# A change to a kernel

A Trainium2 kernel in raw Bass. Each change is traced through the code before it is run; then its result is given, and at the end why.

## The inputs

From the reference program:

~~~python
kernel_name = 'mk_decoder_postln_d4_seqx_r8_efa6a5'
~~~

The reference program's inputs, by name, type and shape:

~~~text
x: float32 [8, 256, 128]
ctx_1024: float32 [8, 64, 128]
mask_BxS2_ik0: int32 [8, 64]
mask_BxS2_bf1: bool [8, 64]
L0_attn_Wq: float32 [128, 128]
L0_attn_Wk: float32 [128, 128]
L0_attn_Wv: float32 [128, 128]
L0_attn_W_G: float32 [128, 128]
L0_attn_W_O: float32 [128, 128]
L0_xattn_Wq: float32 [128, 128]
L0_xattn_bq: float32 [128]
L0_xattn_Wk: float32 [128, 128]
L0_xattn_bk: float32 [128]
L0_xattn_Wv: float32 [128, 128]
L0_xattn_bv: float32 [128]
L0_xattn_Wo: float32 [128, 128]
L0_xattn_bo: float32 [128]
L0_ffn_Wr: float32 [128, 8]
L0_ffn_br: float32 [8]
L0_ffn_W1: float32 [8, 128, 512]
L0_ffn_b1: float32 [8, 512]
L0_ffn_W2: float32 [8, 512, 128]
L0_ffn_b2: float32 [8, 128]
L1_attn_Wq: float32 [128, 128]
L1_attn_bq: float32 [128]
L1_attn_Wk: float32 [128, 128]
L1_attn_bk: float32 [128]
L1_attn_Wv: float32 [128, 128]
L1_attn_bv: float32 [128]
L1_attn_W1: float32 [128, 128]
L1_attn_b1: float32 [128]
L1_attn_W2: float32 [512, 128]
L1_attn_b2: float32 [512]
L1_attn_W3: float32 [128, 512]
L1_attn_b3: float32 [128]
L1_xattn_key_matrix: float32 [128, 128]
L1_xattn_value_matrix: float32 [128, 128]
L1_ffn_Wr: float32 [128, 8]
L1_ffn_br: float32 [8]
L1_ffn_W1: float32 [8, 128, 256]
L1_ffn_b1: float32 [8, 256]
L1_ffn_W2: float32 [8, 256, 128]
L1_ffn_b2: float32 [8, 128]
L2_attn_Wq: float32 [128, 128]
L2_attn_Wk: float32 [128, 128]
L2_attn_Wv: float32 [128, 128]
L2_xattn_Wq: float32 [128, 128]
L2_xattn_bq: float32 [128]
L2_xattn_Wk: float32 [128, 128]
L2_xattn_bk: float32 [128]
L2_xattn_Wv: float32 [128, 128]
L2_xattn_bv: float32 [128]
L2_xattn_Wo: float32 [128, 128]
L2_xattn_bo: float32 [128]
L2_ffn_base_w: float32 [128, 128]
L2_ffn_base_b: float32 [128]
L2_ffn_gate_w: float32 [10, 128]
L2_ffn_lora_A: float32 [8, 16, 128]
L2_ffn_lora_B: float32 [8, 128, 16]
L3_attn_w_qkv: float32 [128, 3072]
L3_attn_w_out: float32 [1024, 128]
L3_attn_b_out: float32 [128]
L3_attn_ln_gamma: float32 [128]
L3_attn_ln_beta: float32 [128]
L3_xattn_Wq: float32 [128, 128]
L3_xattn_bq: float32 [128]
L3_xattn_Wk: float32 [128, 128]
L3_xattn_bk: float32 [128]
L3_xattn_Wv: float32 [128, 128]
L3_xattn_bv: float32 [128]
L3_xattn_Wo: float32 [128, 128]
L3_xattn_bo: float32 [128]
L3_ffn_weight: float32 [128, 128]
L3_ffn_gamma: float32 [128]
L3_ffn_beta: float32 [128]
~~~

## The kernel

This version passes the check below. Parts that the changes do not touch are left out, as marked.

~~~python
import numpy as np
import concourse.bass as bass
from concourse import mybir
from contextlib import ExitStack
ALU = mybir.AluOpType
ACT = mybir.ActivationFunctionType
AX = mybir.AxisListType
F32 = mybir.dt.float32
BF16 = mybir.dt.bfloat16
I32 = mybir.dt.int32
U32 = mybir.dt.uint32
U8 = mybir.dt.uint8
B, S, D, SK = 8, 256, 128, 64
P = 128
CB = 2
CHUNKS = B // CB
T = CB * S
CH = 512
LOADS = 7
LIVE = 4
# ... lines 21 to 26 stand in the diff
         "spm": 4632, "x2": 6852, "lora": 1360, "big": 10760, "x3": 6852, "last": 6604}
CHAIN = [stage for stage, slots in STAGE_SLOTS.items() for _ in range(slots)]
# ... lines 29 to 35 left out
def turns(text):
    done, order = [0] * CHUNKS, []
# ... lines 38 to 106 left out
R_AT, R_TOTAL = spots(ROWS)
GAMMA = [1.0 - 2.0 ** (-5.0 - h) for h in range(8)]
RET_ORDER = [0, 2, 1, 3, 4, 6, 5, 7]
def bf16_parts(value):
    parts = []
# ... lines 112 to 122 left out
        self.next, self.place, self.uses, self.last, self.open = 0, {}, [0] * 8, [None] * 8, set()
    def take(self, pe, name, n=1):
        k = self.next
        while k + n > 8 or any(self.last[j] in self.open for j in range(k, k + n)):
            k = 0 if k + n > 8 else k + 1
        self.next = (k + n) % 8
        for old in {self.last[j] for j in range(k, k + n)} - {None}:
            first, count = self.place[old][0], self.place[old][2]
            pe.wait_ge(self.read_[first], count)
        self.uses[k] += 1
        self.place[name] = (k, n, self.uses[k])
        self.open.add(name)
        for j in range(k, k + n):
            self.last[j] = name
        return self.view(name)
    def view(self, name):
        k, n, _ = self.place[name]
        return self.banks[:, k] if n == 1 else self.banks[:, k:k + n]
    def filled(self, name):
        self.open.discard(name)
        return self.full[self.place[name][0]]
    def made(self, name):
        k, _, count = self.place[name]
        return self.full[k], count
# ... lines 147 to 151 left out
        self.eng, self.step_sem, self.step_name, self.psum, self.sig = eng, step_sem, step_name, psum, sig
        self.count, self.last = count, (step_sem, 0)
    def _next(self, sem, name):
        self.count[name] = self.count.get(name, 0) + 1
        self.last = (sem, self.count[name])
        return sem
    def step(self):
        return self._next(self.step_sem, self.step_name)
    def flag(self, name):
        return self._next(self.sig(name), name)
    def read(self, product):
        self.last = self.psum.copied(product)
        return self.last[0]
    def own(self):
        return self.last
def decoder(nc, x, ctx_t, ctx_d, keep0, keep3, weights, bcols, rows, b2s, out):
    ctx = ExitStack()
    with ctx:
        sb = lambda n, s, d=F32: ctx.enter_context(nc.sbuf_tensor(n, s, d))
        sem = lambda n: ctx.enter_context(nc.semaphore(n))
# ... lines 172 to 174 left out
        small_loaded, consts_made, x_stored = sem("small_loaded"), sem("consts_made"), sem("x_stored")
        setup_step, heads_made = sem("setup_step"), sem("heads_made")
# ... lines 177 to 181 left out
        def sig(name):
            if name not in signals:
                signals[name] = sem(name)
            return signals[name]
        psum = Psum(ctx.enter_context(nc.psum_tensor("banks", [P, 8, CH], F32)), bank_full, bank_read)
# ... lines 187 to 191 left out
        RW = sb("RW", [P, R_TOTAL])
        row = lambda n: RW[:, R_AT[n][0]:R_AT[n][0] + R_AT[n][1]]
        B2 = sb("B2", [8, 2, D])
        ident = sb("ident", [P, P])
        ident16 = sb("ident16", [P, P], BF16)
        ones16 = sb("ones16", [P, P], BF16)
# ... lines 198 to 200 left out
        decay = sb("decay", [P, 8, S])
# ... lines 202 to 204 left out
        shift_parts = sb("shift_parts", [P, 2, 2, 4, 32], BF16)
        head_shifts = {n: sb(f"head_shifts_{n}", [P, 2, 2, 4, 32], BF16) for n in ("x0", "x2", "x3")}
# ... lines 207 to 214 left out
        XALL = sb("XALL", [P, B * S // P, D])
        ABSMAX = sb("ABSMAX", [P, B * S // P])
# ... lines 217 to 222 stand in the diff
        CD = sb("CD", [P, B, 2 * SK])
        KEEP0 = sb("KEEP0", [P, B, SK], I32)
# ... lines 225 to 228 left out
        mv = sb("mv", [P, 16, 2])
        var = sb("var", [P, 16])
        rstd = sb("rstd", [P, 16])
# ... lines 232 to 251 left out
        def bc(ap, axis, n):
            a = ap.unsqueeze(axis)
            shape = list(a.shape)
            shape[axis] = n
            return a.broadcast_to(shape)
# ... lines 257 to 267 left out
        def setup_sp(sp):
# ... lines 269 to 289 left out
            load_group(sp, 6)
            for i in range(2, CHUNKS):
# ... lines 292 to 332 stand in the diff
                                    ALU.add).then_inc(heads_made, 1)
            eye = ident[:].rearrange("p (j n i) -> p j n i", j=4, i=4)
            nc.vector.tensor_reduce(shift_rows[:], eye[:, :, 0:3].rearrange("p j n i -> p i j n"), AX.XY,
# ... lines 336 to 363 stand in the diff
        tiles_of = lambda i: slice(4 * i, 4 * i + 4)
        V, A, G, PE = nc.vector, nc.scalar, nc.gpsimd, nc.tensor
        def idle(n):
            for _ in range(n):
                yield
        def norm_stats(dve, i, src, name, eps):
            dve.eng.wait_ge(*dve.own())
            for t in range(4):
                V.bn_stats(st[:, 4 * i + t, :], src[:, t, :]).then_inc(dve.step(), 1)
            dve.eng.wait_ge(*dve.own())
            for t in range(4):
                V.bn_aggr(mv[:, 4 * i + t, :], st[:, 4 * i + t, :]).then_inc(dve.step(), 1)
            dve.eng.wait_ge(*dve.own())
            V.tensor_scalar(var[:, tiles_of(i)], mv[:, tiles_of(i), 1], eps, None, ALU.add)\
                .then_inc(dve.flag(name + ".var"), 1)
        def norm_rstd(pool, i, name):
            pool.eng.wait_ge(sig(name + ".var"), i + 1)
            G.tensor_tensor(rstd[:, tiles_of(i)], var[:, tiles_of(i)], minus_half[:, 0:4], ALU.pow)\
                .then_inc(pool.flag(name + ".rstd"), 1)
        def norm_shift(pool, i, name):
            pool.eng.wait_ge(*pool.own())
            G.tensor_tensor(shift[:, tiles_of(i)], mean[:, tiles_of(i)], rstd[:, tiles_of(i)], ALU.mult)\
                .then_inc(pool.flag(name + ".offset"), 1)
# ... lines 387 to 402 stand in the diff
                    dve.eng.wait_ge(sig(L + ".xb"), i + 1)
                    base = XB[:, slot(i)]
                dve.eng.wait_ge(*psum.made(f"{product}{i}"))
                ps = psum.view(f"{product}{i}")
                V.tensor_tensor(R[:, i], ps.rearrange("p (t d) -> p t d", t=4), base, ALU.add)\
                    .then_inc(dve.read(f"{product}{i}"), 1)
            norm_stats(dve, i, R[:, i], L, EPS)
        def end_norm_act(act, L, i):
            act.eng.wait_ge(sig(L + ".offset"), i + 1)
# ... lines 412 to 425 stand in the diff
            act.eng.wait_ge(*psum.made(f"{L}.xT{i}"))
# ... lines 427 to 433 stand in the diff
        def project_out_pe(pe, name, src_t, w, i):
# ... lines 435 to 439 left out
        def turn_pe(pe, name, src, i):
            v = psum.take(pe, f"{name}T{i}")
            for t in range(4):
                ins = PE.transpose(v[:, tile(t)], src[:, t, :], ident[:])
            ins.then_inc(psum.filled(f"{name}T{i}"), 1)
        def move_act(act, product, dst):
            act.eng.wait_ge(*psum.made(product))
            A.copy(dst, psum.view(product)).then_inc(act.read(product), 1)
# ... lines 448 to 456 left out
        def end_slots_dve(dve, L, i, product=None, base=None):
# ... lines 458 to 480 left out
        ret_at = [Ret(i) for i in range(CHUNKS)]
        def ret_pe(pe, i):
# ... lines 483 to 485 left out
            for t in range(4):
                ins = PE.transpose(v[:, tile(t)], xc(i)[:, t, :], ident[:])
            ins.then_inc(psum.filled(f"in.xT{i}"), 1)
            yield
# ... lines 490 to 496 stand in the diff
            for half in range(2):
# ... lines 498 to 519 left out
            def values(m):
                b, half = divmod(m, 2)
                if half == 0:
                    psum.take(pe, f"ret.pv{i}.{b}")
                    pe.wait_ge(*psum.copied(f"ret.vg{i}{b}"))
                v = psum.view(f"ret.pv{i}.{b}")
                pe.wait_ge(*psum.copied(f"ret.s{i}.{2 * m + 1}"))
                for key_block in range(2):
                    for h in range(4):
                        at = 16 * (4 * half + h)
                        sd = ret.SD[:, (2 * m + h % 2) % 4, h // 2]
                        values_of = ret.VG[:, 2 * b + key_block, at:at + 32]
                        if key_block == 0:
                            PE.matmul(v[32 * h:32 * h + 32, half * S:half * S + S], values_of, sd[:, 0:256],
                                      start=True, stop=True)
                        else:
                            ins = PE.matmul(v[32 * h:32 * h + 32, half * S + 128:half * S + S], values_of, sd[:, 256:384],
                                            start=False, stop=True, skip_group_check=True)
                if half == 0:
                    ins.then_inc(sig("ret.half"), 1)
                else:
                    ins.then_inc(psum.filled(f"ret.pv{i}.{b}"), 1)
# ... lines 542 to 562 left out
        def ret_act(act, i):
# ... lines 564 to 571 left out
            A.activation(ret.SG, ret.VG[:, :, D:2 * D], ACT.Exp, scale=-1.0).then_inc(act.flag("ret.gexp"), 1)
# ... lines 573 to 583 left out
        def ret_dve(dve, i):
            ret = ret_at[i]
            yield
            yield
# ... lines 588 to 594 stand in the diff
                        m = k // 2 - 2
                        dve.eng.wait_ge(*((sig("ret.half"), CB * i + m // 2 + 1) if m % 2 == 0
                                          else psum.made(f"ret.pv{i}.{m // 2}")))
                    d = decay[:, 2 * (k % 4):2 * (k % 4) + 2, :]
# ... lines 599 to 611 left out
            V.tensor_tensor(y, y, bc(ret.rs, 2, 16), ALU.mult).then_inc(dve.step(), 1)
            dve.eng.wait_ge(*dve.own())
            dve.eng.wait_ge(sig("ret.silu"), i + 1)
            V.tensor_tensor(R[:, i], R[:, i], ret.SG, ALU.mult).then_inc(dve.flag("ret.y"), 1)
            yield
            yield from end_slots_dve(dve, "ret", i, "ret.y.out", xc(i))
        def ret_center_dve(dve, i, b):
# ... lines 619 to 625 left out
            V.tensor_reduce(m, v, AX.X, ALU.add).then_inc(dve.step(), 1)
# ... lines 627 to 629 left out
            V.tensor_tensor(y, v, bc(m, 2, 16), ALU.subtract).then_inc(dve.read(f"ret.o{i}.{b}"), 1)
# ... lines 631 to 660 left out
        tern, tern_neg, tern_w = (R[:, CHUNKS - 1, k] for k in range(3))
# ... lines 662 to 665 left out
        def tern_parts_dve(dve):
# ... lines 667 to 677 left out
            V.tensor_copy(tern16[:], tern).then_inc(dve.flag("tern.w16"), 1)
            V.tensor_tensor(tern_w, tern, w, ALU.mult).then_inc(dve.step(), 1)
            V.tensor_reduce(tern_row_sums[:, 1:2], tern, AX.X, ALU.add, apply_absolute_value=True).then_inc(dve.step(), 1)
            dve.eng.wait_ge(*dve.own())
            V.tensor_reduce(tern_row_sums[:, 0:1], tern_w, AX.X, ALU.add).then_inc(dve.flag("tern.parts"), 1)
        def tern_scale_dve(dve):
            dve.eng.wait_ge(sig("tern.totals"), 1)
# ... lines 685 to 689 left out
        class Cross:
# ... lines 691 to 709 left out
                self.fillr = a(CB, SK, dt=BF16)
            def w(self, n):
# ... lines 712 to 718 stand in the diff
                else:
                    pe.wait_ge(small_loaded, 64)
# ... lines 721 to 727 left out
                x_t_ready(pe, self.before, i)
                v = psum.take(pe, f"{L}.q{i}")
                PE.matmul(v, self.w("Wq"), XT[:, slot(i)], start=True, stop=True).then_inc(psum.filled(f"{L}.q{i}"), 1)
# ... lines 731 to 820 left out
            def act(self, act, i):
# ... lines 822 to 834 left out
                yield
# ... lines 836 to 842 stand in the diff
                L = self.L
                act.eng.wait_ge(*psum.made(f"{L}.hT{i}.{b}"))
                A.copy(self.HL[:, b], psum.view(f"{L}.hT{i}.{b}").bitcast(BF16)[:, 0:S])\
                    .then_inc(act.read(f"{L}.hT{i}.{b}"), 1)
            def exp_act(self, act, i, b):
                L = self.L
                bias = 0.0 if self.keep is None else self.fillc[:, b:b + 1]
                if self.keep is not None and b == 0:
                    act.eng.wait_ge(sig(L + ".fill"), i + 1)
                for pair in range(2):
                    act.eng.wait_ge(*psum.made(f"{L}.s{i}.{b}.{pair}"))
                    A.activation(self.E[:, b, 4 * pair:4 * pair + 4].rearrange("p n q -> p (n q)"),
                                 psum.view(f"{L}.s{i}.{b}.{pair}").rearrange("p j x -> p (j x)"), ACT.Exp,
                                 bias=bias).then_inc(act.read(f"{L}.s{i}.{b}.{pair}"), 1)
# ... lines 857 to 860 left out
            def dve(self, dve, i):
# ... lines 862 to 881 left out
                if L == "x0" and i == 0:
                    tern_scale_dve(dve)
                yield
                if not self.last:
                    yield from end_slots_dve(dve, L, i, f"{L}.o.out", "xb")
                else:
# ... lines 888 to 909 stand in the diff
                dve.eng.wait_ge(*dve.own())
                batches = slice(CB * i, CB * i + CB)
                dve.eng.wait_ge(small_loaded, 64)
                if self.keep is not None:
                    dve.eng.wait_ge(loaded, LOADS * 16)
                    V.tensor_scalar(self.keepf, self.keep[:, batches], 0.0, None, ALU.not_equal).then_inc(dve.step(), 1)
                    V.tensor_scalar(self.keepcf, self.keepc[:, batches], 0.0, None, ALU.not_equal).then_inc(dve.step(), 1)
                    dve.eng.wait_ge(*dve.own())
                    V.tensor_scalar(self.fillc, self.keepcf, 1.0, self.fill, ALU.subtract, ALU.mult).then_inc(dve.step(), 1)
                    col = 0 if self.fill == 1e9 else 1
                    V.tensor_scalar(self.fillr, self.keepf, 1.0, fills[:, col:col + 1],
                                    ALU.subtract, ALU.mult).then_inc(dve.flag(L + ".fill"), 1)
# ... lines 922 to 937 left out
                bias = bc(row(self.p + "_bv").rearrange("p (a j w) -> p a j w", j=2, w=8), 1, CB)
# ... lines 939 to 942 left out
            def maxima_dve(self, dve, i, b):
# ... lines 944 to 950 left out
                parts = [self.shifts[:, b, :, :, 4 * p:4 * p + 4].rearrange("p t j i -> p j t i")
# ... lines 952 to 955 left out
                if self.parts == 3:
                    V.tensor_tensor(self.rest, self.mx, parts[0], ALU.subtract).then_inc(dve.step(), 1)
                    dve.eng.wait_ge(*dve.own())
                    V.tensor_copy(parts[1], self.rest).then_inc(dve.step(), 1)
                    dve.eng.wait_ge(*dve.own())
                    V.tensor_tensor(parts[2], self.rest, parts[1], ALU.subtract).then_inc(dve.flag(L + ".shift"), 1)
                else:
                    V.tensor_tensor(parts[1], self.mx, parts[0], ALU.subtract).then_inc(dve.flag(L + ".shift"), 1)
# ... lines 964 to 974 left out
            def pool(self, pool, i):
# ... lines 976 to 981 left out
                add_bias_pool(pool, L, self.before, self.p + "_bo", i)
                yield
                yield
                if L == "x0" and i == 0:
                    pool.eng.wait_ge(sig("tern.rows"), 1)
                    G.partition_all_reduce(tern_total, tern_row, P, bass.bass_isa.ReduceOp.add)\
                        .then_inc(pool.flag("tern.total"), 1)
                yield
                yield
                if L == "x0" and i == 0:
                    pool.eng.wait_ge(sig("tern.parts"), 1)
# ... lines 993 to 1007 stand in the diff
                yield
        class Moe:
            def __init__(self, i, L, prefix, before, J, b2, top2):
                self.L, self.p, self.before, self.J, self.b2, self.top2 = L, prefix, before, J, b2, top2
# ... lines 1012 to 1096 left out
            def hidden_act(self, act, i, e):
                for j in range(self.J):
                    if self.act_share(j):
                        act.eng.wait_ge(*psum.made(f"{self.L}.h{i}.{e}.{j}"))
                        self.hidden_free(act.eng, i, e)
                        A.activation(self.HT[:, e % 2, j], psum.view(f"{self.L}.h{i}.{e}.{j}"), ACT.Relu,
                                     bias=bcol(self.p + "_b1", e * self.J + j))\
# ... lines 1104 to 1280 left out
        def cos_act(act, i):
# ... lines 1282 to 1298 left out
            for b in range(CB):
# ... lines 1300 to 1302 left out
                for t in range(2):
                    k = 2 * b + t
                    ins = A.activation(cos.PR[:, k], v[:, t * S:t * S + S], ACT.Exp, bias=cos.nb[:, k:k + 1],
                                       scale=cos.rn[:, k, 0:1], accum_out=cos.sm[:, k:k + 1])
# ... lines 1307 to 1331 left out
        def cos_dve(dve, i):
            cos = cos_at[i]
            bias = RW[:, R_AT["L1_attn_bq"][0]:R_AT["L1_attn_bq"][0] + 384]
# ... lines 1335 to 1562 left out
        def sort_dve(dve, i, first, last):
            spm = spm_at[i]
            rows_of = lambda a, w: a.rearrange("p t (n w) -> p (t n) w", w=w)
            for j in range(first, last):
                k, d = SORT_STEPS[j]
                src = (spm.SA, spm.SB)[(j - 1) % 2] if j else spm.Z
# ... lines 1569 to 1689 left out
        def big_pe(pe, i):
# ... lines 1691 to 1738 left out
            def values(n):
                for pair in range(2):
                    pe.wait_ge(*psum.copied(f"big.e{i}.{n}.{pair}"))
                pe.wait_ge(*psum.copied(f"big.v{i}.{n}"))
                if n % 8 == 0:
                    psum.take(pe, f"big.sum{i}.{n // 8}")
                v = psum.view(f"big.sum{i}.{n // 8}")
                for kt in range(2):
                    for h in range(4):
                        ins = PE.matmul(v[32 * h:32 * h + 32, 0:S], group_column[:, n % 8].rearrange("p a c -> p (a c)"),
                                        big.E[:, n % 2, h, kt, :], start=n % 8 == 0 and kt == 0,
                                        stop=n % 8 == 7 and kt == 1, skip_group_check=True)
                if n % 8 == 7:
                    ins.then_inc(psum.filled(f"big.sum{i}.{n // 8}"), 1)
                v = psum.take(pe, f"big.o{i}.{n}")
                for kt in range(2):
                    for h in range(4):
                        ins = PE.matmul(v[32 * h:32 * h + 32, 0:S], big.VV[:, n % 4, kt, 32 * h:32 * h + 32],
                                        big.E[:, n % 2, h, kt, :], start=kt == 0, stop=kt == 1)
                ins.then_inc(psum.filled(f"big.o{i}.{n}"), 1)
# ... lines 1759 to 1805 left out
        def big_act(act, i):
# ... lines 1807 to 1838 left out
            for n in range(GROUPS + 1):
                if n + 2 < GROUPS:
                    copies(n + 2)
                if n < GROUPS:
                    for pair in range(2):
# ... lines 1844 to 1846 left out
                        A.activation(big.E[:, n % 2, 2 * pair:2 * pair + 2].rearrange("p a b q -> p a (b q)"),
                                     psum.view(f"big.e{i}.{n}.{pair}"), ACT.Exp,
                                     scale=32 ** -0.5).then_inc(act.read(f"big.e{i}.{n}.{pair}"), 1)
# ... lines 1850 to 1857 left out
        def big_dve(dve, i):
            big = big_at[i]
            def maxima(n):
# ... lines 1861 to 1872 left out
                V.tensor_tensor(shift_parts[:, n % 2, :, :, 1], mx, shift_parts[:, n % 2, :, :, 0],
                                ALU.subtract).then_inc(dve.flag("big.shift"), 1)
# ... lines 1875 to 1889 left out
            def bias(b):
# ... lines 1891 to 1898 left out
            for n in range(GROUPS + 1):
# ... lines 1900 to 1905 left out
                if n == 11:
                    bias(0)
                yield
# ... lines 1909 to 1927 stand in the diff
            yield from end_slots_pool(pool, "big", i)
        x0 = [Cross(i, "x0", "L0_xattn", "ret", 0, KEEP0, KEEPC0, 1e9) for i in range(CHUNKS)]
        moe0 = [Moe(i, "moe0", "L0_ffn", "x0", 4, 0, True) for i in range(CHUNKS)]
        moe1 = [Moe(i, "moe1", "L1_ffn", "one", 2, 1, False) for i in range(CHUNKS)]
        x2 = [Cross(i, "x2", "L2_xattn", "spm", 5, None, None, 0.0) for i in range(CHUNKS)]
        x3 = [Cross(i, "x3", "L3_xattn", "big", 6, KEEP3, KEEPC3, 1e8, last=True) for i in range(CHUNKS)]
# ... lines 1934 to 1936 left out
        STAGES = {"ret": (ret_pe, ret_act, ret_dve, ret_pool), "x0": of_chunk(x0),
# ... lines 1938 to 1950 left out
        class last:
            a = Carve(None, "last")
            amax, scale, inv, f = a(1), a(1), a(1), a(1)
            Q16 = a(CHUNKS, 4, D, dt=BF16)
            QT = a(CHUNKS, 4 * P, dt=BF16)
# ... lines 1956 to 1986 stand in the diff
            V.tensor_tensor(last.f, tern_delta, last.scale, ALU.mult).then_inc(dve.step(), 1)
            for c in range(CHUNKS):
                q = XB[:, slot(c)]
# ... lines 1990 to 2001 stand in the diff
                norm_stats(dve, c, last.RR[:, c], "last", EPS)
            c = CHUNKS - 1
            dve.eng.wait_ge(sig("last.rstd"), c + 1)
            for t in range(2):
                k = 4 * c + t
                ins = V.tensor_scalar(last.OUT[:, c, t], last.RR[:, c, t], mv[:, k, 0:1], rstd[:, k:k + 1],
                                      ALU.subtract, ALU.mult)
                if t:
                    ins.then_inc(dve.flag("last.half"), 1)
# ... lines 2011 to 2020 stand in the diff
                    t += 0 if c < CHUNKS - 1 else 2
                    k = 4 * c + t
                    ins = A.activation(last.OUT[:, c, t], last.RR[:, c, t], ACT.Identity, bias=shift[:, k:k + 1],
                                       scale=rstd[:, k:k + 1])
# ... lines 2025 to 2030 left out
            return [Own(eng, sem, f"step {k}", psum, sig, count) for k, sem in enumerate(steps)]
# ... lines 2032 to 2038 stand in the diff
            def _(eng):
# ... lines 2040 to 2044 left out
            def _(eng):
                setup_dve(eng)
                dve = owns(eng, dve_step)
                run(2, lambda i: dve[i])
                last_dve(dve[CHUNKS - 1])
# ... lines 2050 to 2056 stand in the diff
            @block.sync
            def _(sp):
                setup_sp(sp)
                live = {}
                for i, stage in ORDER:
                    if stage in ("moe0", "moe1"):
                        if (i, stage) not in live:
                            live[i, stage] = {"moe0": moe0, "moe1": moe1}[stage][i].sp(sp, i)
                        next(live[i, stage], None)
                for c in range(CHUNKS):
# ... lines 2067 to 2070 left out
                sp.wait_ge(x_stored, 16 * CHUNKS)
# ... lines 2072 to 2123 left out
~~~

## The check

Each version is built for the chip and then run in the instruction-level simulator with its race detector on. The run must end, and the outputs must be finite and agree with the reference within bounds. A version can fail by a data race, a semaphore race, a deadlock, NaN or inf, wrong values, a read of memory that it has not written, or a refusal by the build. The simulator fills memory that was never written with NaN and refuses most reads of bytes that still belong to an earlier tile.

## Change 1, to the kernel above

~~~diff
--- before.py
+++ after.py
@@ -21,6 +21,8 @@
 RING = 3
 OUTS = 12
 EPS = 1e-5
+ROUND = 1.5 * 2.0 ** 23
+ENDS = ["ret", "x0", "moe0", "cos", "one", "moe1", "spm", "x2", "lora", "big"]
 STAGE_SLOTS = {"ret": 15, "x0": 10, "moe0": 11, "cos": 10, "one": 4, "moe1": 11, "spm": 16, "x2": 10, "lora": 5,
                "big": 24, "x3": 11}
 WORDS = {"ret": 7008, "x0": 6852, "moe0": 4836, "cos": 4764, "one": 1160, "moe1": 2788,
@@ -217,6 +219,7 @@
         tern16 = sb("tern16", [P, D], BF16)
         tern_sums = sb("tern_sums", [P, 8])
         rstd_fin = sb("rstd_fin", [P, 16])
+        minus_round = sb("minus_round", [P, 1])
         R = sb("R", [P, CHUNKS, 4, D])
         XB = sb("XB", [P, LIVE, 4, D])
         XT = sb("XT", [P, LIVE, T])
@@ -292,41 +295,43 @@
                 sp.dma_start(XALL[:, 4 * i:4 * i + 4], x[:, 4 * i:4 * i + 4]).then_inc(x_loaded[i], 16)
         def setup_pool(pool):
             pool.memset(ident[:], 0.0).then_inc(setup_step, 1)
+            pool.memset(ones16[:], 1.0).then_inc(setup_step, 1)
+            pool.wait_ge(setup_step, 2)
+            pool.affine_select(ident[:], ident[:], pattern=[[-1, P]], compare_op=ALU.not_equal, fill=1.0,
+                               base=0, channel_multiplier=1).then_inc(setup_step, 1)
+            for h in range(8):
+                pool.iota(decay[:, h, :], [[1, S]], base=0, channel_multiplier=-1,
+                          allow_small_or_imprecise_dtypes=True).then_inc(setup_step, 1)
             pool.memset(head_of8[:], 1.0).then_inc(setup_step, 1)
             pool.memset(head_of16[:], 0.0).then_inc(setup_step, 1)
-            pool.memset(shift_parts[:], 0.0).then_inc(setup_step, 1)
-            for parts in head_shifts.values():
-                pool.memset(parts[:], 0.0).then_inc(setup_step, 1)
             pool.memset(minus_half[:], -0.5).then_inc(setup_step, 1)
+            pool.memset(minus_round[:], -ROUND).then_inc(setup_step, 1)
             pool.memset(zeros[:], 0.0).then_inc(setup_step, 1)
             pool.iota(expert[:], [[1, 8]], base=0, channel_multiplier=0,
                       allow_small_or_imprecise_dtypes=True).then_inc(setup_step, 1)
-            for h in range(8):
-                pool.iota(decay[:, h, :], [[1, S]], base=0, channel_multiplier=-1,
-                          allow_small_or_imprecise_dtypes=True).then_inc(setup_step, 1)
-            pool.memset(ones16[:], 1.0).then_inc(setup_step, 1)
-            pool.wait_ge(setup_step, 19)
-            pool.affine_select(ident[:], ident[:], pattern=[[-1, P]], compare_op=ALU.not_equal, fill=1.0,
-                               base=0, channel_multiplier=1).then_inc(setup_step, 1)
-            pool.wait_ge(setup_step, 20)
+            pool.wait_ge(setup_step, 12)
             pool.affine_select(head_of8[:], head_of8[:], pattern=[[-8, 16]], compare_op=ALU.is_ge, fill=0.0,
                                base=0, channel_multiplier=1).then_inc(setup_step, 1)
-            pool.wait_ge(setup_step, 21)
+            pool.wait_ge(setup_step, 18)
             pool.affine_select(head_of8[:], head_of8[:], pattern=[[8, 16]], compare_op=ALU.is_ge, fill=0.0,
                                base=7, channel_multiplier=-1).then_inc(setup_step, 1)
-            pool.tensor_copy(ident16[:], ident[:]).then_inc(setup_step, 1)
-            pool.wait_ge(consts_made, 8)
             for h in range(8):
+                pool.wait_ge(consts_made, h + 1)
                 pool.affine_select(decay[:, h, :], decay[:, h, :], pattern=[[1, S]], compare_op=ALU.is_ge,
                                    fill=0.0, base=0, channel_multiplier=-1).then_inc(setup_step, 1)
-            pool.wait_ge(setup_step, 31)
+            pool.wait_ge(setup_step, 27)
         def setup_act(act):
-            act.wait_ge(setup_step, 18)
             for h in range(8):
+                act.wait_ge(setup_step, 4 + h)
                 nc.scalar.activation(decay[:, h, :], decay[:, h, :], ACT.Exp,
                                      scale=float(np.log(GAMMA[RET_ORDER[h]]))).then_inc(consts_made, 1)
         def setup_dve(dve):
-            dve.wait_ge(setup_step, 23)
+            nc.vector.memset(shift_parts[:], 0.0).then_inc(heads_made, 1)
+            for parts in head_shifts.values():
+                nc.vector.memset(parts[:], 0.0).then_inc(heads_made, 1)
+            dve.wait_ge(setup_step, 3)
+            nc.vector.tensor_copy(ident16[:], ident[:]).then_inc(heads_made, 1)
+            dve.wait_ge(setup_step, 19)
             nc.vector.tensor_reduce(head_of16[:], head_of8[:].rearrange("p (h b) -> p h b", b=2), AX.X,
                                     ALU.add).then_inc(heads_made, 1)
             nc.vector.tensor_reduce(head_in_group[:], head_of8[:].rearrange("p (j i) -> p i j", i=4), AX.X,
@@ -336,28 +341,28 @@
                                     ALU.add).then_inc(heads_made, 1)
             nc.vector.tensor_reduce(fill_rows[:], eye[:, :, 0, 0:3].rearrange("p j i -> p i j"), AX.X,
                                     ALU.add).then_inc(heads_made, 1)
-            dve.wait_ge(heads_made, 4)
+            dve.wait_ge(heads_made, 9)
             nc.vector.tensor_copy(pick_heads[:].rearrange("p a h k -> p (a h) k"),
                                   bc(shift_rows[:], 2, SK)).then_inc(heads_made, 1)
             for col, value in enumerate((1e9, 1e8)):
                 fill, (high, middle, low) = fills[:, col:col + 1], bf16_parts(value)
                 nc.vector.tensor_scalar(fill, fill_rows[:, 0:1], high, None, ALU.mult).then_inc(heads_made, 1)
-                dve.wait_ge(heads_made, 6 + 3 * col)
+                dve.wait_ge(heads_made, 11 + 3 * col)
                 nc.vector.scalar_tensor_tensor(fill, fill_rows[:, 1:2], middle, fill, ALU.mult,
                                                ALU.add).then_inc(heads_made, 1)
-                dve.wait_ge(heads_made, 7 + 3 * col)
+                dve.wait_ge(heads_made, 12 + 3 * col)
                 nc.vector.scalar_tensor_tensor(fill, fill_rows[:, 2:3], low, fill, ALU.mult,
                                                ALU.add).then_inc(heads_made, 1)
-            dve.wait_ge(heads_made, 5)
+            dve.wait_ge(heads_made, 10)
             nc.vector.tensor_reduce(odd_even[:], head_of16[:].rearrange("p (h b) -> p b h", b=2), AX.X,
                                     ALU.add).then_inc(heads_made, 1)
             nc.vector.tensor_tensor(group_column[:], bc(bc(expert[:], 2, 4), 3, 8), bc(bc(expert[:], 1, 4), 1, 8),
                                     ALU.is_equal).then_inc(heads_made, 1)
             nc.vector.tensor_reduce(group_row[:], ident[:].rearrange("p (h c) -> p c h", h=4)[:, 0:8], AX.X,
                                     ALU.add).then_inc(heads_made, 1)
-            dve.wait_ge(heads_made, 14)
+            dve.wait_ge(heads_made, 19)
             nc.vector.tensor_copy(spread_group[:], bc(group_row[:], 2, 32)).then_inc(heads_made, 1)
-            dve.wait_ge(heads_made, 15)
+            dve.wait_ge(heads_made, 20)
         def xc(i):
             return XALL[:, 4 * i:4 * i + 4]
         slot = lambda i: i % LIVE
@@ -387,16 +392,11 @@
         def norm_mean(pool, i, name):
             pool.eng.wait_ge(sig(name + ".var"), i + 1)
             G.tensor_scalar(mean[:, tiles_of(i)], mv[:, tiles_of(i), 0], -1.0, None, ALU.mult).then_inc(pool.step(), 1)
-        def norm_apply(dve, i, src, dst, name, ready=None):
-            dve.eng.wait_ge(sig(name + ".rstd"), i + 1)
+        def scale_rows(dve, i, rows_, gamma, dst=None):
             for t in range(4):
                 k = 4 * i + t
-                ins = V.tensor_scalar(dst[:, t, :], src[:, t, :], mv[:, k, 0:1], rstd[:, k:k + 1],
-                                      ALU.subtract, ALU.mult)
-                if t == 3 and ready:
-                    ins.then_inc(dve.flag(ready), 1)
-                else:
-                    ins.then_inc(dve.step(), 1)
+                V.scalar_tensor_tensor((rows_ if dst is None else dst)[:, t], rows_[:, t], mv[:, k, 0:1], row(gamma),
+                                       ALU.subtract, ALU.mult).then_inc(dve.step(), 1)
         def end_sum_dve(dve, L, i, product=None, base=None):
             if product:
                 if base == "xb":
@@ -412,14 +412,15 @@
             for t in range(4):
                 k = 4 * i + t
                 ins = A.activation(xc(i)[:, t], R[:, i, t], ACT.Identity, bias=shift[:, k:k + 1], scale=rstd[:, k:k + 1])
-                if t == 3:
+                if t % 2:
                     ins.then_inc(act.flag(L + ".x"), 1)
                 else:
                     ins.then_inc(act.step(), 1)
         def end_pe(pe, L, i):
-            pe.wait_ge(sig(L + ".x"), i + 1)
             v = psum.take(pe, f"{L}.xT{i}")
             for t in range(4):
+                if t % 2 == 0:
+                    pe.wait_ge(sig(L + ".x"), 2 * i + 1 + t // 2)
                 ins = PE.transpose(v[:, tile(t)], xc(i)[:, t, :], ident[:])
             ins.then_inc(psum.filled(f"{L}.xT{i}"), 1)
         def end_act(act, L, i):
@@ -427,7 +428,7 @@
             A.copy(XT[:, slot(i)], psum.view(f"{L}.xT{i}")).then_inc(act.read(f"{L}.xT{i}"), 1)
         def add_bias_pool(pool, L, before, bias, i):
             pool.eng.wait_ge(small_loaded, 64)
-            pool.eng.wait_ge(sig(before + ".x"), i + 1)
+            pool.eng.wait_ge(sig(before + ".x"), 2 * i + 2)
             G.tensor_tensor(XB[:, slot(i)], xc(i), bc(row(bias), 1, 4), ALU.add).then_inc(pool.flag(L + ".xb"), 1)
         def x_t_ready(pe, before, i):
             pe.wait_ge(*psum.copied(f"{before}.xT{i}"))
@@ -490,7 +491,7 @@
             pe.wait_ge(w_loaded[0], 16)
             x_t_ready(pe, "in", i)
             x_t = XT[:, slot(i)]
-            for n, w in (("q", "L0_attn_Wq"), ("k", "L0_attn_Wk")):
+            for n, w in (("k", "L0_attn_Wk"), ("q", "L0_attn_Wq")):
                 v = psum.take(pe, f"ret.{n}{i}")
                 PE.matmul(v, W(w), x_t, start=True, stop=True).then_inc(psum.filled(f"ret.{n}{i}"), 1)
             w0 = S_AT["L0_attn_Wv"][0]
@@ -588,7 +589,7 @@
             for k in range(PAIRS + 2):
                 if k < PAIRS:
                     if i == 0 and k == 0:
-                        dve.eng.wait_ge(setup_step, 31)
+                        dve.eng.wait_ge(setup_step, 27)
                     dve.eng.wait_ge(*psum.made(f"ret.s{i}.{k}"))
                     v = psum.view(f"ret.s{i}.{k}")
                     if k >= 4:
@@ -712,7 +713,7 @@
                 return W(f"{self.p}_{n}")
             def pe(self, pe, i):
                 L = self.L
-                pe.wait_ge(heads_made, 15)
+                pe.wait_ge(heads_made, 20)
                 pe.wait_ge(loaded, LOADS * 16)
                 if self.group:
                     pe.wait_ge(w_loaded[self.group], 16)
@@ -836,7 +837,10 @@
                 move_act(act, f"{L}.oT{i}", self.OT)
                 yield
                 if self.last:
-                    yield from idle(3)
+                    yield
+                    yield
+                    end_norm_act(act, L, i)
+                    yield
                 else:
                     yield from end_slots_act(act, L, i)
             def shift_act(self, act, i, b):
@@ -888,22 +892,19 @@
                     end_sum_dve(dve, L, i, f"{L}.o.out", "xb")
                     V.tensor_scalar(rstd_fin[:, tiles_of(i)], mv[:, tiles_of(i), 1], 1.0 + EPS, EPS * EPS, ALU.mult, ALU.add)\
                         .then_inc(dve.flag("fin.var"), 1)
+                    y = XB[:, slot(i)]
+                    scale_rows(dve, i, R[:, i], "L3_ffn_gamma", y)
                     yield
-                    y = XB[:, slot(i)]
                     dve.eng.wait_ge(sig("fin.rstd"), i + 1)
+                    dve.eng.wait_ge(*dve.own())
                     for t in range(4):
                         k = 4 * i + t
-                        V.tensor_scalar(y[:, t], R[:, i, t], mv[:, k, 0:1], rstd_fin[:, k:k + 1],
-                                        ALU.subtract, ALU.mult).then_inc(dve.step(), 1)
-                    dve.eng.wait_ge(*dve.own())
-                    V.tensor_tensor(y, y, bc(row("L3_ffn_gamma"), 1, 4), ALU.mult).then_inc(dve.step(), 1)
-                    dve.eng.wait_ge(*dve.own())
-                    V.tensor_tensor(y, y, bc(row("L3_ffn_beta"), 1, 4), ALU.add).then_inc(dve.step(), 1)
+                        V.scalar_tensor_tensor(y[:, t], y[:, t], rstd_fin[:, k:k + 1], row("L3_ffn_beta"),
+                                               ALU.mult, ALU.add).then_inc(dve.step(), 1)
                     yield
                     dve.eng.wait_ge(*dve.own())
                     V.tensor_reduce(ABSMAX[:, tiles_of(i)], y, AX.X, ALU.max,
                                     apply_absolute_value=True).then_inc(dve.step(), 1)
-                    norm_apply(dve, i, R[:, i], xc(i), L)
                     yield
             def start_dve(self, dve, i):
                 L = self.L
@@ -993,15 +994,13 @@
                     G.partition_all_reduce(tern_totals, tern_row_sums, P, bass.bass_isa.ReduceOp.add)\
                         .then_inc(pool.flag("tern.totals"), 1)
                 yield from idle(3)
-                if not self.last:
-                    norm_mean(pool, i, L)
                 if self.last:
                     pool.eng.wait_ge(sig("fin.var"), i + 1)
                     fin = rstd_fin[:, tiles_of(i)]
                     G.tensor_tensor(fin, fin, minus_half[:, 0:4], ALU.pow).then_inc(pool.flag("fin.rstd"), 1)
+                norm_mean(pool, i, L)
                 norm_rstd(pool, i, L)
-                if not self.last:
-                    norm_shift(pool, i, L)
+                norm_shift(pool, i, L)
                 yield
                 if self.last:
                     yield
@@ -1909,19 +1908,22 @@
             divide(1, range(4))
             yield
             bias(1)
-            y, r = XB[:, slot(i)], R[:, i]
+            r = R[:, i]
             norm_stats(dve, i, r, "bign", 1e-6)
-            yield
-            norm_apply(dve, i, r, y, "bign")
-            dve.eng.wait_ge(*dve.own())
-            V.tensor_tensor(y, y, bc(row("L3_attn_ln_gamma"), 1, 4), ALU.mult).then_inc(dve.step(), 1)
-            dve.eng.wait_ge(*dve.own())
-            V.tensor_tensor(y, y, bc(row("L3_attn_ln_beta"), 1, 4), ALU.add).then_inc(dve.step(), 1)
-            dve.eng.wait_ge(*dve.own())
-            V.tensor_tensor(r, y, xc(i), ALU.add).then_inc(dve.step(), 1)
+            scale_rows(dve, i, r, "L3_attn_ln_gamma")
+            yield
+            dve.eng.wait_ge(sig("big.xb"), i + 1)
+            dve.eng.wait_ge(sig("bign.rstd"), i + 1)
+            dve.eng.wait_ge(*dve.own())
+            for t in range(4):
+                k = 4 * i + t
+                V.scalar_tensor_tensor(r[:, t], r[:, t], rstd[:, k:k + 1], XB[:, slot(i), t], ALU.mult, ALU.add)\
+                    .then_inc(dve.step(), 1)
             yield from end_slots_dve(dve, "big", i)
         def big_pool(pool, i):
-            yield from idle(3)
+            yield
+            add_bias_pool(pool, "big", "lora", "L3_attn_ln_beta", i)
+            yield from idle(2)
             yield from idle(GROUPS + 2)
             norm_rstd(pool, i, "bign")
             yield
@@ -1956,31 +1958,38 @@
             RR = a(CHUNKS, 4, D)
             OUT = a(CHUNKS, 4, D)
         def last_pe(pe):
-            for c in range(CHUNKS):
+            def turn(c):
                 pe.wait_ge(sig("last.q"), c + 1)
                 v = psum.take(pe, f"last.qT{c}").bitcast(BF16)
                 for t in range(4):
                     ins = PE.transpose(v[:, tile(t)], last.Q16[:, c, t], ident16[:])
                 ins.then_inc(psum.filled(f"last.qT{c}"), 1)
-            pe.wait_ge(sig("tern.w16"), 1)
-            for c in range(CHUNKS):
+            def product(c):
                 pe.wait_ge(*psum.copied(f"last.qT{c}"))
                 v = psum.take(pe, f"last.y{c}")
                 for t in range(4):
                     ins = PE.matmul(v[:, tile(t)], last.QT[:, c, tile(t)], tern16[:], start=True, stop=True)
                 ins.then_inc(psum.filled(f"last.y{c}"), 1)
+            v = psum.take(pe, "last.max")
+            pe.wait_ge(sig("last.rowmax"), 1)
+            PE.transpose(v[:, 0:P], last.amax.broadcast_to([P, P]), ident[:]).then_inc(psum.filled("last.max"), 1)
+            pe.wait_ge(sig("tern.w16"), 1)
+            turn(0)
+            for c in range(1, CHUNKS):
+                turn(c)
+                product(c - 1)
+            product(CHUNKS - 1)
         def last_pool(pool):
-            pool.eng.wait_ge(sig("last.rowmax"), 1)
-            G.partition_all_reduce(last.scale, last.amax, P, bass.bass_isa.ReduceOp.max).then_inc(pool.flag("last.max"), 1)
             for c in range(CHUNKS):
                 norm_mean(pool, c, "last")
                 norm_rstd(pool, c, "last")
                 norm_shift(pool, c, "last")
         def last_dve(dve):
-            ROUND = 1.5 * 2.0 ** 23
             dve.eng.wait_ge(*dve.own())
             V.tensor_reduce(last.amax, ABSMAX[:], AX.X, ALU.max).then_inc(dve.flag("last.rowmax"), 1)
-            dve.eng.wait_ge(sig("last.max"), 1)
+            dve.eng.wait_ge(*psum.made("last.max"))
+            V.tensor_reduce(last.scale, psum.view("last.max")[:, 0:P], AX.X, ALU.max).then_inc(dve.read("last.max"), 1)
+            dve.eng.wait_ge(*dve.own())
             V.tensor_scalar(last.scale, last.scale, 1e-8, 1.0 / 127, ALU.max, ALU.mult).then_inc(dve.step(), 1)
             dve.eng.wait_ge(*dve.own())
             V.reciprocal(last.inv, last.scale).then_inc(dve.step(), 1)
@@ -1990,12 +1999,11 @@
                 dve.eng.wait_ge(*dve.own())
                 V.tensor_scalar(q, q, last.inv, 127.0, ALU.mult, ALU.min).then_inc(dve.step(), 1)
                 dve.eng.wait_ge(*dve.own())
-                V.tensor_scalar(q, q, -127.0, ROUND, ALU.max, ALU.add).then_inc(dve.step(), 1)
-                dve.eng.wait_ge(*dve.own())
-                V.tensor_scalar(last.Q16[:, c], q, ROUND, None, ALU.subtract).then_inc(dve.flag("last.q"), 1)
+                V.tensor_scalar(q, q, -127.0, ROUND, ALU.max, ALU.add).then_inc(dve.flag("last.rounded"), 1)
             for c in range(CHUNKS):
                 dve.eng.wait_ge(*psum.made(f"last.y{c}"))
                 v = psum.view(f"last.y{c}")
+                dve.eng.wait_ge(sig("x3.x"), 2 * c + 2)
                 V.scalar_tensor_tensor(last.RR[:, c].rearrange("p t d -> p (t d)"), v, last.f,
                                        xc(c).rearrange("p t d -> p (t d)"),
                                        ALU.mult, ALU.add).then_inc(dve.read(f"last.y{c}"), 1)
@@ -2011,10 +2019,19 @@
                 else:
                     ins.then_inc(dve.step(), 1)
         def last_act(act):
-            for c in range(CHUNKS):
+            def whole(c):
+                act.eng.wait_ge(sig("last.rounded"), c + 1)
+                A.activation(last.Q16[:, c], XB[:, slot(c)], ACT.Identity, bias=minus_round[:])\
+                    .then_inc(act.flag("last.q"), 1)
+            def copy(c):
                 act.eng.wait_ge(*psum.made(f"last.qT{c}"))
                 v = psum.view(f"last.qT{c}").bitcast(BF16)
                 A.copy(last.QT[:, c], v[:, 0:4 * P]).then_inc(act.read(f"last.qT{c}"), 1)
+            whole(0)
+            for c in range(1, CHUNKS):
+                whole(c)
+                copy(c - 1)
+            copy(CHUNKS - 1)
             for c in range(CHUNKS):
                 act.eng.wait_ge(sig("last.offset"), c + 1)
                 for t in range(4 if c < CHUNKS - 1 else 2):
@@ -2032,7 +2049,7 @@
         with nc.Block(no_gpsimd_drain=True) as block:
             @block.tensor
             def _(eng):
-                eng.wait_ge(setup_step, 23)
+                eng.wait_ge(setup_step, 3)
                 run(0, lambda i: eng)
                 last_pe(eng)
             @block.scalar
@@ -2050,7 +2067,7 @@
             @block.gpsimd
             def _(eng):
                 setup_pool(eng)
-                eng.wait_ge(heads_made, 15)
+                eng.wait_ge(heads_made, 20)
                 pool = owns(eng, pool_step)
                 run(3, lambda i: pool[i])
                 last_pool(pool[0])
~~~

### Trace

1. Hunks in order.
   - New constants `ROUND` and `ENDS`; new SBUF `minus_round` [P,1].
   - Setup is reordered on Pool, ACT and DVE, and `setup_step` and `heads_made` are renumbered.
   - `norm_apply` is replaced by `scale_rows`.
   - `.x` is signalled twice per chunk; `end_pe` and `add_bias_pool` are renumbered.
   - `ret` takes k before q; its wait becomes 27. Cross waits for `heads_made` 20.
   - x3 normalises `xc` on ACT, and its DVE tail is rewritten. Pool makes mean and shift for x3 too.
   - `big` applies gamma early and adds `XB` = xc + beta.
   - In `last`, the max goes through a PE transpose, ACT writes `Q16`, and turns and products interleave.
   - The PE start wait becomes 3; the Pool wait becomes 20.

2. Pool setup count.
   - ident memset 1, ones16 2, ident select 3, decay iotas 4 to 11.
   - head_of8 12, head_of16 13, minus_half 14, minus_round 15, zeros 16, expert 17.
   - head_of8 selects 18 and 19, decay selects 20 to 27.
   - The waits fit: 2 before the ident select, 12 before the first head_of8 select, 18 before the second, 27 at the end.
   - ACT waits `4 + h`: h=0 at 4, h=4 at 8, h=7 at 11, each exactly its iota. Pool waits `consts_made, h + 1` before masking that same head.

3. DVE setup count.
   - shift_parts 1, three head_shifts 2 to 4, ident16 5 (after `setup_step, 3`).
   - Four reductions give 6 to 9, wait 9, pick_heads 10.
   - Fills col 0: 11, wait 11, 12, wait 12, 13. Col 1: 14, wait 14, 15, wait 15, 16.
   - odd_even 17, group_column 18, group_row 19, wait 19, spread_group 20.
   - The wait on 19 of `setup_step` covers head_of8, the older head_of16 memset and expert. The numbers close.

4. Does an early reader lose cover now that PE starts at 3 and ACT at 11?
   - PE's first instruction transposes `xc` with `ident`, complete at 3; ones16 is complete at 2.
   - `ident16` is now a DVE product. Cross waits `heads_made, 20`, and `last_pe` comes later still.
   - In `ret`, anything past the masked scores follows DVE, which ran its setup first. Whether the left-out ret lines read `ident16` or `zeros` earlier is not shown.
   - `minus_round` (15) is read by ACT after `last.rounded`, from a DVE that waited for 19. It is initialised and ordered.

5. The `.x` counts: t=1 and t=3 flag, so chunk 0 gives 1, 2; chunk 2 gives 5, 6; chunk 3 gives 7, 8.
   - `end_pe` waits `2 * i + 1 + t // 2` at t=0 and t=2: for i=3 these are 7 and 8.
   - `add_bias_pool` waits `2 * i + 2`. The t=0 write precedes t=1 on ACT, whose queue the Trainium skill (PSUM page) calls strict FIFO.
   - Left-out lines could hold another `.x` wait.

6. ret k/q swap: product names carry their bank, so consumers wait by name through `made` and `copied`. If ACT copies q first it waits one matmul longer; PE's q bank does not depend on k's copy. No cycle.

7. `scale_rows`: (row − mean) × gamma, one pointer scalar and fp32 SBUF operands, legal on DVE.
   - Is `mv` complete? `norm_stats` waits `dve.own()` after the bn_aggr loop, before writing var. Yes.
   - In-place R in `big` follows bn_stats, also waited. The XB destination in x3 was last read by the base add, which `norm_stats` waits for at its start.

8. x3 DVE tail: after `fin.rstd` and `own()`, y × rstd_fin + beta.
   - Algebraically ((R−m)γ)·r+β equals the old form.
   - The reduce is behind `yield` and an own wait.

9. x3 slots, 11 in all, counted back from the last yield.
   - DVE: sum 8, apply 9, reduce 10. Pool norm: 8. ACT: oT copy 7, end_norm 10; old `idle(3)` and the new body both yield three times.
   - Pool needs only DVE's slot 8 flags, and ACT's slot 10 needs Pool's offset. No backward dependence.
   - ACT overwrites `xc(i)`: the Pool reader made `x3.xb`, which DVE awaited before var, so it is ordered. Pool's `norm_mean` precedes rstd, and `norm_shift` waits on the later rstd flag.

10. `big`: Pool writes XB after `lora.x` ≥ 2i+2.
    - The earlier reader of XB fed lora's own norm, so it is done. DVE waits `big.xb` and `bign.rstd`, then computes r·rstd + (xc+beta), the old sum.
    - Who next overwrites rstd? Pool for "big", after `big.var`, which follows an own wait over these four instructions.
    - x3's add_bias overwrites XB only after `big.x`. Slot(i) is i%4 with four chunks, so none is shared.
    - Whether left-out `big` lines use XB in between is not shown.
    - Pool yields: 1 + 2 replace 3. Same.

11. `last.max`: `last.amax` [P,1] is broadcast to [P,P] with step 0 and transposed with the fp32 ident.
    - By `out = in.T @ identity`, out[m,n] = amax[n]; reducing along X gives the global max on every partition. The output is 512 bytes in one bank.
    - PE waits `last.rowmax`; DVE waits `made("last.max")`; the reduce has one PSUM input. `dve.read` then `own()` orders the scale step.
    - The source is an ordinary strided operand; the data is written before the read.

12. ACT rounding: `q` + ROUND is stored as fp32 in XB, and Identity with bias −ROUND is an exact integer of size at most 127, exact in bf16. `last.rounded` c+1 orders it; no one writes XB later.
    - Q16 needs the arena free of x3 use: DVE's last stage follows chunk 3's end, and ACT follows DVE.

13. Interleave.
    - ACT: whole0, whole1, copy0, whole2, copy1, whole3, copy2, copy3.
    - PE: turn0, turn1, product0, turn2, product1, turn3, product2, product3.
    - turn1 needs whole1; product0 needs copy0; copy0 needs turn0. No cycle, since DVE's rounding loop waits on no product.
    - Takes: max, four qT and four y make nine, so y3 returns to max's bank, already read by DVE.

14. Final norms: DVE waits `x3.x` 2c+2 before RR. Thus `mv`, `rstd` and `shift` are rewritten only after ACT's x3 reads. Without the all-reduce, Pool is held by `last.var`. The space added is one small column.

15. Weighing: no printed line yields a fault. The riskiest new access is ACT's overwrite of `xc` for x3 and its later DVE read, closed by `dve.eng.wait_ge(sig("x3.x"), 2 * c + 2)`. What remains is the left-out readers of `.x`, `zeros` and `ident16`, and the step-0 transpose operand. The forecast is a pass.

Verdict before the run: it passes the check (chance of passing: 84 in 100).

### Result

The version passed the check.

## Why change 1 passed

A near version read memory that it had not written, or went out of bounds:

~~~text
RuntimeError: Attempt to read data for sbuf tensor minus_round (id: 39) accessed memory that's uninitialized
~~~

From that version to this one (the hunks that bear on the fault; 8 others are left out):

~~~diff
--- before.py
+++ after.py
@@ -296,39 +296,41 @@
         def setup_pool(pool):
             pool.memset(ident[:], 0.0).then_inc(setup_step, 1)
+            pool.memset(ones16[:], 1.0).then_inc(setup_step, 1)
+            pool.wait_ge(setup_step, 2)
+            pool.affine_select(ident[:], ident[:], pattern=[[-1, P]], compare_op=ALU.not_equal, fill=1.0,
+                               base=0, channel_multiplier=1).then_inc(setup_step, 1)
+            for h in range(8):
+                pool.iota(decay[:, h, :], [[1, S]], base=0, channel_multiplier=-1,
+                          allow_small_or_imprecise_dtypes=True).then_inc(setup_step, 1)
             pool.memset(head_of8[:], 1.0).then_inc(setup_step, 1)
             pool.memset(head_of16[:], 0.0).then_inc(setup_step, 1)
-            pool.memset(shift_parts[:], 0.0).then_inc(setup_step, 1)
-            for parts in head_shifts.values():
-                pool.memset(parts[:], 0.0).then_inc(setup_step, 1)
             pool.memset(minus_half[:], -0.5).then_inc(setup_step, 1)
+            pool.memset(minus_round[:], -ROUND).then_inc(setup_step, 1)
             pool.memset(zeros[:], 0.0).then_inc(setup_step, 1)
             pool.iota(expert[:], [[1, 8]], base=0, channel_multiplier=0,
                       allow_small_or_imprecise_dtypes=True).then_inc(setup_step, 1)
-            for h in range(8):
-                pool.iota(decay[:, h, :], [[1, S]], base=0, channel_multiplier=-1,
-                          allow_small_or_imprecise_dtypes=True).then_inc(setup_step, 1)
-            pool.memset(ones16[:], 1.0).then_inc(setup_step, 1)
-            pool.wait_ge(setup_step, 19)
-            pool.affine_select(ident[:], ident[:], pattern=[[-1, P]], compare_op=ALU.not_equal, fill=1.0,
-                               base=0, channel_multiplier=1).then_inc(setup_step, 1)
-            pool.wait_ge(setup_step, 20)
+            pool.wait_ge(setup_step, 12)
             pool.affine_select(head_of8[:], head_of8[:], pattern=[[-8, 16]], compare_op=ALU.is_ge, fill=0.0,
                                base=0, channel_multiplier=1).then_inc(setup_step, 1)
-            pool.wait_ge(setup_step, 21)
+            pool.wait_ge(setup_step, 18)
             pool.affine_select(head_of8[:], head_of8[:], pattern=[[8, 16]], compare_op=ALU.is_ge, fill=0.0,
                                base=7, channel_multiplier=-1).then_inc(setup_step, 1)
-            pool.tensor_copy(ident16[:], ident[:]).then_inc(setup_step, 1)
-            pool.wait_ge(consts_made, 8)
             for h in range(8):
+                pool.wait_ge(consts_made, h + 1)
                 pool.affine_select(decay[:, h, :], decay[:, h, :], pattern=[[1, S]], compare_op=ALU.is_ge,
                                    fill=0.0, base=0, channel_multiplier=-1).then_inc(setup_step, 1)
-            pool.wait_ge(setup_step, 31)
+            pool.wait_ge(setup_step, 27)
         def setup_act(act):
-            act.wait_ge(setup_step, 18)
             for h in range(8):
+                act.wait_ge(setup_step, 4 + h)
                 nc.scalar.activation(decay[:, h, :], decay[:, h, :], ACT.Exp,
                                      scale=float(np.log(GAMMA[RET_ORDER[h]]))).then_inc(consts_made, 1)
         def setup_dve(dve):
-            dve.wait_ge(setup_step, 23)
+            nc.vector.memset(shift_parts[:], 0.0).then_inc(heads_made, 1)
+            for parts in head_shifts.values():
+                nc.vector.memset(parts[:], 0.0).then_inc(heads_made, 1)
+            dve.wait_ge(setup_step, 3)
+            nc.vector.tensor_copy(ident16[:], ident[:]).then_inc(heads_made, 1)
+            dve.wait_ge(setup_step, 19)
             nc.vector.tensor_reduce(head_of16[:], head_of8[:].rearrange("p (h b) -> p h b", b=2), AX.X,
                                     ALU.add).then_inc(heads_made, 1)
~~~

The easiest break is `minus_round`. The change allocates it with `sb("minus_round", [P, 1])` and makes ACT read it as `bias=minus_round[:]` when it fills `last.Q16`. The only writer is `pool.memset(minus_round[:], -ROUND).then_inc(setup_step, 1)`, the fifteenth increment of `setup_step`.

The deciding rule is from the check: a version can fail by a read of memory that it has not written. The near version had the tensor and a read of it, as the message shows, but its `setup_pool` lacked this memset. The message names the tensor `minus_round` and calls it uninitialized. It does not name the instruction; the reader is likely the ACT activation in `whole(c)`, the only printed read.

Order also holds. DVE passes `dve.wait_ge(setup_step, 19)` before it can signal `last.rounded`, and ACT waits on `last.rounded` before the read, so memset 15 is complete.

The added memset also enters the count: ident 1, ones16 2, select 3, iotas 4 to 11, head_of8 12, head_of16 13, minus_half 14, minus_round 15, zeros 16, expert 17, head_of8 selects 18 and 19, decay selects 20 to 27. The waits 2, 3, `4 + h`, 12, 18, 19 and 27 match it. On `heads_made`, five increments come before the four reductions, so 4, 5, 14 and 15 become 9, 10, 19 and 20.

The trace in hindsight. The forecast was right. Step 4 decided it: it found the fifteenth increment as the writer of `minus_round` and ordered it before ACT's read through `last.rounded`. Steps 2 and 3 recount correctly: 27 for `setup_step`, 20 for `heads_made`. Step 13's nine takes also recount. Steps 4, 5 and 10 left doubts on omitted lines (early readers of `ident16` or `zeros`, other `.x` waits, XB inside `big`), and step 12 took the arena's freedom from stage order with the carving unseen. The pass settles these for the simulator only. The step-0 transpose operand of step 11 is accepted by build and simulator; on a chip it is not run.

To carry over. When a constant moves from an immediate into a new SBUF operand, find the instruction that writes that tensor, then check that the reader is ordered after it and that every wait on the same setup semaphore for an increment behind the new one counts it.
